# A change to a kernel

A Trainium2 kernel in Tile for eight cores. Each change is traced through the code before it is run; then its result is given, and at the end why.

## The inputs

From the reference program:

~~~python
kernel_name = 'mk_macaron_d1_jaxref_r8_27e66d'
~~~

The reference program's inputs, by name, type and shape, before any split over the cores:

~~~text
L0_attn_x: bfloat16 [8, 256, 256]
L0_attn_w_q: bfloat16 [256, 256]
L0_attn_w_k: bfloat16 [256, 256]
L0_attn_w_v: bfloat16 [256, 256]
L0_attn_w_o: bfloat16 [256, 256]
L0_attn_gate: bfloat16 [1]
L0_attn_memories: bfloat16 [4, 256, 256]
L0_attn_memory_norms: bfloat16 [4, 256]
L0_ffn_w_gate: bfloat16 [256, 64]
L0_ffn_w_shared_up: bfloat16 [256, 128]
L0_ffn_w_shared_down: bfloat16 [64, 256]
L0_ffn_w_up: bfloat16 [64, 256, 64]
L0_ffn_w_down: bfloat16 [64, 32, 256]
~~~

## The kernel

This version passes the check below.

~~~python
import concourse.tile as tile
from concourse import bass, mybir
from contextlib import ExitStack
BF = mybir.dt.bfloat16
F32 = mybir.dt.float32
ACT = mybir.ActivationFunctionType
OP = mybir.AluOpType
AX = mybir.AxisListType
GROUPS = [list(range(8))]
def input_shard_spec():
    return {"L0_attn_x": (("core_a", "core_b", "hbm"), None, None)}
class K:
    def __init__(self, tc, ins, outs):
        self.turn = 0
        self.tc, self.nc, self.outs = tc, tc.nc, outs
        self.ins = {k: v[tuple(slice(None) for _ in v.shape)] for k, v in ins.items()}
    def ps(self, shape, dtype=F32, name="ps", b=None):
        if b is None:
            k, self.turn = self.turn, (self.turn + 1) % 8
        else:
            k = (self.base + b) % 8
        return self.psum.tile(shape, dtype, name=name, tag=f"b{k}")
    def mm(self, out, lhsT, rhs, start, stop=True):
        return self.nc.tensor.matmul(out, lhsT, rhs, start=start, stop=stop, skip_group_check=True)
    def loads(self):
        nc, ins = self.nc, self.ins
        W = self.wp
        self.x0 = W.tile([128, 2, 256], BF, name="x0")
        nc.sync.dma_start(out=self.x0[:], in_=ins["L0_attn_x"].flatten_outer_dims().rearrange("(t p) c -> p t c", p=128))
        self.wg = W.tile([128, 2, 64], BF, name="wg")
        nc.scalar.dma_start(out=self.wg[:], in_=ins["L0_ffn_w_gate"].rearrange("(p j) e -> p j e", j=2))
        self.wut, self.wu, self.wd = [], [], []
        up = ins["L0_ffn_w_up"].rearrange("(a e) (p j) h -> a p e (j h)", a=2, j=4)
        for q in range(8):
            if q % 2 == 0:
                t2 = W.tile([128, 8, 4, 64], BF, name=f"wu{q}")
                for a in range(2):
                    nc.sync.dma_start(out=t2[64 * a:64 * a + 64].rearrange("p e j h -> p e (j h)"), in_=up[a, :, 4 * q:4 * q + 8, :])
            self.wut.append(t2[:, 4 * (q % 2):4 * (q % 2) + 4])
            self.wu.append(W.tile([128, 4, 2, 4, 32], BF, name=f"wr{q}"))
        self.wsu = W.tile([128, 4, 128], BF, name="wsu")
        for a in range(2):
            nc.sync.dma_start(out=self.wsu[64 * a:64 * a + 64], in_=ins["L0_ffn_w_shared_up"].rearrange("(p j) e -> p j e", j=4))
        self.wsd = W.tile([128, 256], BF, name="wsd")
        nc.vector.memset(self.wsd[64:128, :], 0.0)
        nc.sync.dma_start(out=self.wsd[0:64, :], in_=ins["L0_ffn_w_shared_down"])
        down = ins["L0_ffn_w_down"].rearrange("(a q e) h c -> a (e h) q c", a=2, e=4)
        for q in range(2):
            t = W.tile([128, 2, 4, 256], BF, name=f"wd{q}")
            for a in range(2):
                nc.sync.dma_start(out=t[:, a], in_=down[a, :, 4 * q:4 * q + 4, :])
            self.wd.append(t)
        self.wn = {n: W.tile([128, 2, 256], BF, name="n" + n) for n in ("w_q", "w_k", "w_v", "w_o")}
        for n in ("w_q", "w_k", "w_v"):
            self.load_weight(n)
        self.gate = W.tile([128, 1], BF, name="gate")
        nc.sync.dma_start(out=self.gate[:], in_=ins["L0_attn_gate"].unsqueeze(0).to_broadcast([128, 1]))
        self.nrm = W.tile([4, 256], BF, name="nrm")
        nc.sync.dma_start(out=self.nrm[:], in_=ins["L0_attn_memory_norms"])
        self.mem = W.tile([128, 4, 2, 256], BF, name="mem")
    def load_weight(self, n):
        pat = "(p t) c -> p t c" if n == "w_o" else "(t p) c -> p t c"
        self.nc.sync.dma_start(out=self.wn[n][:], in_=self.ins["L0_attn_" + n].rearrange(pat, p=128))
    def load_attention(self):
        self.load_weight("w_o")
        self.nc.sync.dma_start(out=self.mem[:], in_=self.ins["L0_attn_memories"].rearrange("m (t p) e -> p m t e", p=128))
    def relay(self, q):
        eng = self.nc.gpsimd if q in (1, 3, 5, 6, 7) else self.nc.vector
        for v in range(2):
            eng.tensor_copy(out=self.wu[q][:, :, v], in_=self.wut[q][:, :, :, 32 * v:32 * v + 32].rearrange("p e j h -> p j e h"))
    def consts(self):
        nc, C = self.nc, self.cp
        g = nc.gpsimd
        U32 = mybir.dt.uint32
        self.junk = C.tile([128, 512], BF, name="junk")
        nc.vector.memset(self.junk[:].bitcast(U32), 0x3C003C00)
        self.pid = nc.vector.partition_id()
        self.eps = C.tile([128, 1], F32, name="eps")
        nc.vector.memset(self.eps[:], 1e-5)
        self.eps4 = C.tile([128, 1], F32, name="eps4")
        nc.vector.memset(self.eps4[:], 4e-5)
        self.neg1 = C.tile([128, 1], F32, name="neg1")
        nc.vector.memset(self.neg1[:], -1.0)
        one = C.tile([128, 128], F32, name="one")
        g.memset(one[:], 1.0)
        self.ones32 = one
        self.mean32 = C.tile([128, 128], F32, name="mean32")
        nc.vector.memset(self.mean32[:], 1.0 / 256)
        self.id32 = C.tile([128, 128], F32, name="id32")
        g.affine_select(out=self.id32[:], in_=one[:], pattern=[[-1, 128]], compare_op=OP.is_equal, fill=0.0, base=0, channel_multiplier=1)
        tri = C.tile([8, 8], BF, name="tri")
        g.affine_select(out=tri[:], in_=one[0:8, 0:8], pattern=[[1, 8]], compare_op=OP.is_gt, fill=0.0, base=0, channel_multiplier=-1)
        self.id = C.tile([128, 128], BF, name="idb")
        g.tensor_copy(out=self.id[:], in_=self.id32[:])
        self.id2 = C.tile([128, 128], BF, name="id2")
        nc.vector.tensor_scalar_mul(out=self.id2[:], in0=self.id32[:], scalar1=2.0)
        self.um = C.tile([128, 257], BF, name="um")
        g.memset(self.um[:, 128:257], 1.0)
        g.affine_select(out=self.um[:, 0:128], in_=one[:], pattern=[[1, 128]], compare_op=OP.is_gt, fill=0.0, base=0, channel_multiplier=-1)
        self.onesb = self.um[:, 256:257]
        self.tri = tri
        self.wm = C.tile([32, 2, 256], BF, name="wm")
        self.negb = C.tile([128, 128], BF, name="negb")
        nc.vector.memset(self.negb[:], -1.0)
        self.hs = C.tile([128, 256], BF, name="hs")
        nc.vector.memset(self.hs[64:128, :], 0.0)
    def consts2(self):
        nc, C = self.nc, self.cp
        g = nc.gpsimd
        U32 = mybir.dt.uint32
        one = self.ones32
        NEG = -1.0e9
        zero = C.tile([128, 128], BF, name="zero")
        g.memset(zero[:], 0.0)
        self.mqk = C.tile([128, 128], BF, name="mqk")
        self.mkq = C.tile([128, 128], BF, name="mkq")
        g.affine_select(out=self.mqk[:], in_=zero[:], pattern=[[-1, 128]], compare_op=OP.is_ge, fill=NEG, base=0, channel_multiplier=1)
        g.affine_select(out=self.mkq[:], in_=zero[:], pattern=[[1, 128]], compare_op=OP.is_ge, fill=NEG, base=0, channel_multiplier=-1)
        self.aug = C.tile([128, 1], F32, name="aug")
        a4 = C.tile([128, 4], F32, name="a4")
        g.affine_select(out=a4[:], in_=one[:, 0:4], pattern=[[-32, 4]], compare_op=OP.is_equal, fill=0.0, base=-16, channel_multiplier=1)
        self.a4 = a4
        self.wqp = C.tile([128, 2, 16, 32], BF, name="wqp")
        g.memset(self.wqp[:].bitcast(U32), 0)
        self.wkp = C.tile([128, 2, 16, 32], BF, name="wkp")
        g.memset(self.wkp[:].bitcast(U32), 0)
        self.negm = [C.tile([128, n, 4, 32], BF, name=f"negm{k}") for k, n in enumerate((4, 2, 2))]
        for t in self.negm:
            g.memset(t[:].bitcast(U32), 0)
        self.vaug = C.tile([128, 2, 16, 17], BF, name="vaug")
        g.memset(self.vaug[:, :, :, 16], 1.0)
    def bank(self, dtype=F32, name="b", b=None):
        return self.ps([128, 512 if dtype == F32 else 1024], dtype, name=name, b=b)[:]
    def busy(self, p, n):
        for k in range(n):
            self.mm(p, self.id[:], self.junk[:, 0:p.shape[-1]], start=True)
    def warm(self, n):
        p = self.bank(name="wu")
        for k in range(n):
            self.mm(p, self.junk[:, 0:128], self.junk[:], start=(k == 0))
    def attn_weights(self, names, b=None):
        nc, C = self.nc, self.cp
        ps = {}
        for n in names:
            src = self.wn[n]
            q = self.bank(BF, name="wT", b=b)
            p = q[:, 0:512].rearrange("p (j c) -> p j c", j=2)
            for j in range(2):
                for t in range(2):
                    blk = src[:, t, j::2] if n != "w_o" else src[:, t, j * 128:(j + 1) * 128]
                    nc.tensor.transpose(p[:, j, t * 128:(t + 1) * 128], blk, self.id[:])
            if n == "w_v":
                self.nT = C.tile([128, 2, 4], BF, name="nT")
                self.nTs = C.tile([128, 2, 4], BF, name="nTs")
                for t in range(2):
                    nc.tensor.transpose(q[:, 512 + 4 * t:516 + 4 * t], self.nrm[:, t * 128:(t + 1) * 128], self.id[0:4, 0:4])
                norms = q[:, 512:520].rearrange("p (t m) -> p t m", t=2)
            ps[n] = p
        def evacuate():
            for n, p in ps.items():
                if n == "w_q":
                    self.wqT = C.tile([128, 2, 256], BF, name="wqT")
                    nc.scalar.activation(out=self.wqp[:, :, :, 0:16], in_=p.rearrange("p j (h d) -> p j h d", d=16), func=ACT.Copy, scale=0.25)
                    nc.scalar.copy(out=self.wqT[:], in_=p)
                elif n == "w_k":
                    nc.scalar.copy(out=self.wkp[:, :, :, 0:16], in_=p.rearrange("p j (h d) -> p j h d", d=16))
                elif n == "w_v":
                    self.wvT = C.tile([128, 2, 256], BF, name="wvT")
                    nc.scalar.copy(out=self.wvT[:], in_=p)
                    nc.scalar.copy(out=self.nT[:], in_=norms)
                    nc.scalar.activation(out=self.nTs[:], in_=norms, func=ACT.Copy, scale=1.0 / 256)
                else:
                    self.woT = C.tile([128, 2, 256], BF, name="woT")
                    nc.scalar.copy(out=self.woT[:].rearrange("p j (c t) -> p j t c", t=2), in_=p.rearrange("p j (t c) -> p j t c", t=2))
        return evacuate
    def gates(self):
        nc, C = self.nc, self.cp
        self.g = C.tile([128, 2], F32, name="g")
        nc.scalar.activation(out=self.g[:, 0:1], in_=self.gate[:], func=ACT.Exp, scale=-1.0)
        nc.scalar.activation(out=self.g[:, 1:2], in_=self.gate[:], func=ACT.Exp, scale=1.0)
    def finish_gates(self):
        nc = self.nc
        nc.vector.tensor_reduce(out=self.aug[:], in_=self.a4[:], axis=AX.X, op=OP.add)
        nc.vector.tensor_scalar_add(out=self.g[:], in0=self.g[:], scalar1=1.0)
        nc.vector.reciprocal(out=self.g[:], in_=self.g[:])
    def stats(self, x, t):
        nc, S = self.nc, self.sp
        if t == 0:
            self.st = S.tile([128, 2, 6], F32, name="st")
            self.mv = S.tile([128, 2, 2], F32, name="mv")
            self.rs = S.tile([128, 2], F32, name="rs")
        nc.vector.bn_stats(out=self.st[:, t, :], in_=x)
        nc.vector.bn_aggr(out=self.mv[:, t, :], in_=self.st[:, t, :])
    def rstd(self, t, eps=None):
        nc = self.nc
        nc.scalar.activation(out=self.rs[:, t:t + 1], in_=self.mv[:, t, 1:2], func=ACT.Ln, bias=(eps or self.eps)[:])
        nc.scalar.activation(out=self.rs[:, t:t + 1], in_=self.rs[:, t:t + 1], func=ACT.Exp, scale=-0.5)
    def xhat(self, out, x, mv, rs, t):
        self.nc.vector.tensor_scalar(out=out, in0=x, scalar1=mv[:, t, 0:1], scalar2=rs[:, t:t + 1], op0=OP.subtract, op1=OP.mult)
    def raw_transpose(self, x, first):
        nc, S = self.nc, self.sp
        if first:
            p = self.bank(BF, name="xr")
            for t in range(2):
                for j in range(2):
                    nc.tensor.transpose(p[:, 256 * j + 128 * t:256 * j + 128 * t + 128], x[:, t, j::2], self.id[:])
            xr = S.tile([128, 2, 256], BF, name="xr")
            nc.scalar.copy(out=xr[:], in_=p[:, 0:512].rearrange("p (j c) -> p j c", j=2))
            return xr
        xr = S.tile([128, 2, 256], F32, name="xr32")
        ps = [self.bank(name="xr") for t in range(2)]
        for t in range(2):
            for j in range(2):
                nc.tensor.transpose(ps[t][:, 128 * j:128 * j + 128], x[:, t, j::2], self.id32[:])
        for t in range(2):
            nc.scalar.copy(out=xr[:, :, t * 128:(t + 1) * 128], in_=ps[t][:, 0:256].rearrange("p (j c) -> p j c", j=2))
        return xr
    def norm_ffn(self, x):
        nc, S = self.nc, self.sp
        xnb = S.tile([128, 2, 256], BF, name="xnb")
        xT = S.tile([128, 4, 256], BF, name="xT")
        pb = [self.bank(BF, name="xTp") for t in range(2)]
        for t in range(2):
            self.xhat(xnb[:, t], x[t], self.mv, self.rs, t)
            for j in range(4):
                for a in range(2):
                    nc.tensor.transpose(pb[t][64 * a:64 * a + 64, 128 * j:128 * j + 128], xnb[:, t, j::4], self.id[:])
        for t in range(2):
            nc.scalar.copy(out=xT[:, :, t * 128:(t + 1) * 128], in_=pb[t][:, 0:512].rearrange("p (j c) -> p j c", j=4))
        self.nrs = S.tile([128, 2], F32, name="nrs")
        nc.gpsimd.tensor_scalar_mul(out=self.nrs[:], in0=self.rs[:], scalar1=-1.0)
        return xT
    def norm_attn(self, acc, x1):
        nc, S = self.nc, self.sp
        xn = [S.tile([128, 256], BF, name=f"xna{t}") for t in range(2)]
        xT = [S.tile([128, 2, 128], BF, name=f"xTa{t}") for t in range(2)]
        def hat(t):
            self.xhat(xn[t][:], acc[t], self.mv, self.rs, t)
        def half(t):
            nc.vector.tensor_scalar_mul(out=x1[:, t, :], in0=acc[t], scalar1=0.5)
        def transpose(t):
            p = self.bank(BF, name="xTp", b=7)
            for j in range(2):
                nc.tensor.transpose(p[:, 128 * j:128 * j + 128], xn[t][:, j::2], self.id[:])
            nc.scalar.copy(out=xT[t][:], in_=p[:, 0:256].rearrange("p (j c) -> p j c", j=2))
        return hat, half, transpose, xT
    def logits(self, xr, first, between=None):
        nc, S = self.nc, self.sp
        b = self.bank(name="gate")
        lg = b[:, 0:128].rearrange("p (t e) -> p t e", t=2)
        if first:
            self.ncs = self.cp.tile([128, 64], F32, name="ncs")
            for j in range(2):
                self.mm(b[:, 128:192], self.negb[:], self.wg[:, j, :], start=(j == 0))
        for t in range(2):
            for j in range(2):
                self.mm(lg[:, t, :], xr[:, j, t * 128:(t + 1) * 128] if first else xr[t][:, j, :], (self.wg if first else self.wg32)[:, j, :], start=(not first and t == 0 and j == 0))
        xT = between() if between else None
        if first:
            self.relay(0)
            self.relay(1)
            nc.vector.tensor_copy(out=self.ncs[:], in_=b[:, 128:192])
        z = S.tile([128, 2, 64], F32, name="z")
        for t in range(2):
            nc.vector.scalar_tensor_tensor(out=z[:, t, :], in0=self.ncs[:], scalar=self.mv[:, t, 0:1], in1=lg[:, t, :], op0=OP.mult, op1=OP.add)
        return (xT, z) if between else z
    def open_counts(self, li):
        allc = self.sp.tile([8, 64], BF, name=f"allc{li}")
        stack = ExitStack()
        cc = stack.enter_context(self.tc.collective(replica_groups=GROUPS, shared_outs=[allc[:]], sems=1))
        self.counts = (allc, stack, cc)
    def ffn(self, x, z, xT, li, out_dt, tail):
        nc, S = self.nc, self.sp
        first = li == 0
        allc, stack, cc = self.counts
        nrs = self.nrs
        banks = {}
        h = [S.tile([128, 2, 256], BF, name=f"h{kk}") for kk in range(8)]
        def up(kk):
            ps = [self.bank(name=f"up{a}") for a in range(2)]
            wu = self.wu[kk]
            for gv in range(2):
                for j in range(4):
                    for a in range(2):
                        r = slice(64 * a, 64 * a + 64)
                        self.mm(ps[a][:, 256 * gv:256 * gv + 256], wu[r, j, gv].rearrange("p e h -> p (e h)"), xT[r, j, :], start=(gv == 0 and j == 0), stop=(j == 3))
            banks[kk] = ps
        def silu(kk, direct=False):
            sg = S.tile([128, 2, 256], BF, name="sg", bufs=3)
            for a in range(2):
                nc.scalar.activation(out=sg[:, a], in_=banks[kk][a][:, 0:256], func=ACT.Silu)
                if direct:
                    nc.vector.tensor_mul(out=h[kk][:, a], in0=sg[:, a], in1=banks[kk][a][:, 256:512])
            if direct:
                return
            vb = S.tile([128, 2, 256], BF, name="vb", bufs=3)
            for a in range(2):
                nc.scalar.copy(out=vb[:, a], in_=banks[kk][a][:, 256:512])
            nc.vector.tensor_mul(out=h[kk][:], in0=sg[:], in1=vb[:])
        s = S.tile([128, 2, 64], F32, name="s")
        top = S.tile([128, 2, 8], F32, name="top")
        mask = S.tile([128, 2, 64], BF, name="mask")
        ws = S.tile([128, 2, 64], F32, name="ws")
        den = S.tile([128, 2], F32, name="den")
        w = S.tile([128, 2, 64], BF, name="w")
        for t in range(2):
            nc.vector.max(out=top[:, t, :], in_=z[:, t, :])
        for t in range(2):
            nc.vector.tensor_scalar(out=mask[:, t, :], in0=z[:, t, :], scalar1=top[:, t, 5:6], scalar2=None, op0=OP.is_ge)
        def count():
            cp = self.bank(name="cp")[0:1, 0:64]
            for t in range(2):
                self.mm(cp, self.onesb, mask[:, t, :], start=(t == 0))
            cnt = S.tile([1, 64], BF, name=f"cnt{li}")
            nc.vector.tensor_copy(out=cnt[:], in_=cp)
            inc = cc.remote_dma_broadcast_einops(allc[:], cnt[:], remote_sem=cc.sems[0], repeat="R p f -> S (R p) f")
            return inc
        if not first:
            inc = count()
            self.keep()
        for t in range(2):
            nc.scalar.activation(out=s[:, t, :], in_=z[:, t, :], func=ACT.Exp, scale=nrs[:, t:t + 1])
        nc.scalar.activation(out=s[:], in_=s[:], func=ACT.Ln, bias=1.0)
        nc.scalar.activation(out=s[:], in_=s[:], func=ACT.Exp, scale=-1.0)
        nc.scalar.preload_act_table_set("silu_and_others")
        up(0)
        if first:
            inc = count()
        if first:
            self.relay(2)
            self.relay(3)
            self.relay(5)
            self.relay(6)
        up(1)
        for t in range(2):
            nc.vector.scalar_tensor_tensor(out=ws[:, t, :], in0=z[:, t, :], scalar=top[:, t, 5:6], in1=s[:, t, :], op0=OP.is_ge, op1=OP.mult, accum_out=den[:, t:t + 1])
        nc.vector.reciprocal(out=den[:], in_=den[:])
        for t in range(2):
            nc.vector.tensor_scalar_mul(out=w[:, t, :], in0=ws[:, t, :], scalar1=den[:, t:t + 1])
        if first:
            self.relay(4)
        def position():
            self.pp, self.pw = pp, pw = [self.bank(name=n) for n in ("pp", "pw")]
            for a in range(2):
                e, c = slice(32 * a, 32 * a + 32), 256 * a
                self.mm(pp[0:32, c:c + 256], mask[:, 0, e], self.um[:, 0:256], start=(a == 0), stop=False)
                self.mm(pp[0:32, c + 128:c + 256], mask[:, 1, e], self.um[:, 0:128], start=False, stop=False)
                for t in range(2):
                    self.mm(pw[0:32, c + 128 * t:c + 128 * t + 128], w[:, t, e], self.id[:], start=(a == 0 and t == 0))
        if not first:
            position()
        up(2)
        silu(0, True)
        if first:
            position()
        pp, pw = self.pp, self.pw
        wbs = S.tile([128, 8, 2, 256], BF, name="wbs")
        def capacity():
            cc.wait_inc(cc.sems[0], inc, acquire=[allc[:]])
            stack.close()
            if tail is not None:
                tail(None, None)
            for a in range(2):
                self.mm(pp[0:32, 256 * a:256 * a + 256], allc[:, 32 * a:32 * a + 32], self.ind[:].to_broadcast([8, 256]), start=False)
            wm = self.wm
            nc.vector.scalar_tensor_tensor(out=wm[:].rearrange("e a c -> e (a c)"), in0=pp[0:32, :], scalar=128.0, in1=pws[:], op0=OP.is_lt, op1=OP.mult)
            for kk in range(8):
                (nc.gpsimd if kk in (1, 4, 7) else nc.sync).dma_start(out=wbs[:, kk].rearrange("p a c -> p (a c)"), in_=wm[4 * kk:4 * kk + 4].rearrange("e a c -> e (a c)").unsqueeze(1).to_broadcast([4, 32, 512]))
            if first:
                self.load_attention()
                self.consts2()
        if first:
            silu(1, True)
        pws = S.tile([32, 512], F32, name="pws")
        nc.scalar.copy(out=pws[:], in_=pw[0:32, :])
        if not first:
            capacity()
            silu(1, True)
        up(3)
        if first:
            self.relay(7)
            self.wg32 = self.cp.tile([128, 2, 64], F32, name="wg32")
            nc.gpsimd.tensor_copy(out=self.wg32[:], in_=self.wg[:])
            self.ind = self.cp.tile([8, 1], BF, name="ind")
            nc.vector.tensor_copy(out=self.ind[:], in_=self.tri[:, bass.ds(self.pid, 1)])
        silu(2, True)
        if first:
            capacity()
        up(4)
        def weigh(kk):
            (nc.gpsimd if not first and kk in (0, 2, 4) else nc.vector).tensor_mul(out=h[kk][:], in0=h[kk][:], in1=wbs[:, kk])
        silu(3, True)
        up(5)
        silu(4, True)
        up(6)
        weigh(0)
        silu(5)
        up(7)
        weigh(1)
        silu(6)
        weigh(2)
        self.base = self.turn
        sh = [self.bank(name=f"sh{a}") for a in range(2)]
        for j in range(4):
            for a in range(2):
                r = slice(64 * a, 64 * a + 64)
                self.mm(sh[a][0:64, 0:256], self.wsu[r, j, 64 * a:64 * a + 64], xT[r, j, :], start=(j == 0), stop=(j == 3))
        silu(7)
        weigh(3)
        if first:
            evacuate = self.attn_weights(["w_k", "w_q", "w_v"])
        acc = [self.bank(name=f"acc{t}")[:, 0:256] for t in range(2)]
        sgs = S.tile([64, 256], BF, name="sgs")
        nc.scalar.activation(out=sgs[:], in_=sh[1][0:64, 0:256], func=ACT.Silu)
        nc.scalar.preload_act_table_set("natural_log_exp_and_others")
        if first:
            self.gates()
            evacuate()
        nc.vector.tensor_mul(out=self.hs[0:64, :], in0=sgs[:], in1=sh[0][0:64, 0:256])
        if first:
            for t in range(2):
                self.mm(acc[t], self.id2[:], x[:, t, :], start=True, stop=False)
        def down(kk, t):
            for m in range(2):
                self.mm(acc[t], h[kk][:, m, t * 128:(t + 1) * 128], self.wd[kk // 4][:, m, kk % 4, :], start=(not first and kk == 0 and m == 0), stop=(kk == 7 and m == 1))
        for kk in range(4, 8):
            weigh(kk)
        y = S.tile([128, 2, 256], out_dt, name=f"y{li}")
        for t in range(2):
            for kk in range(8):
                down(kk, t)
                if kk == 2:
                    self.mm(acc[t], self.hs[:, t * 128:(t + 1) * 128], self.wsd[:], start=False, stop=False)
                if t == 1 and kk == 6 and first:
                    norm[2](0)
            if first:
                if t == 0:
                    pre = [self.ps([128, 4, 128], name="sc", b=k) for k in (0, 1, 4)]
                    blocks = self.mqk[:].unsqueeze(1).to_broadcast([128, 4, 128])
                    nc.vector.tensor_copy(out=pre[0][:], in_=blocks)
                if t == 1:
                    self.attn_weights(["w_o"], 5)()
                self.stats(acc[t], t)
                self.rstd(t, self.eps4)
                if t == 0:
                    self.finish_gates()
                    norm = self.norm_attn(acc, y)
                    norm[0](0)
                    norm[1](0)
                    for p in pre[1:]:
                        nc.scalar.copy(out=p[:], in_=blocks)
            else:
                nc.vector.scalar_tensor_tensor(out=y[:, t, :], in0=acc[t], scalar=0.5, in1=x[:, t, :], op0=OP.mult, op1=OP.add)
                tail(y, t)
        if first:
            return self.attention(norm, y, pre)
        return acc, y
    def attention(self, norm, x1, pre):
        nc, S = self.nc, self.sp
        hat, half, transpose, xT = norm
        ROWS = [slice(32 * j, 32 * j + 32) for j in range(4)]
        B2, B3, B4, B5, B6, B0, B1, B7 = range(8)
        q = [S.tile([128, 4, 128], BF, name=f"q{t}") for t in range(2)]
        k = [S.tile([128, 4, 128], BF, name=f"k{t}") for t in range(2)]
        qa = [S.tile([128, n, 128], BF, name=f"qa{c}") for c, n in enumerate((4, 2, 2))]
        pr = [[S.tile([128, 4, 128], BF, name=f"pr{c}{j}") for j in range(4)] for c in range(3)]
        loc = [S.tile([128, 16, 16], BF, name=f"loc{t}") for t in range(2)]
        sb, eb = {}, {}
        def project(w, t, b):
            p = self.ps([128, 4, 128], name="pj", b=b)
            for i in range(4):
                for j in range(2):
                    self.mm(p[:, i, :], w[:, j, 4 * i:4 * i + 4, :].rearrange("p a b -> p (a b)"), xT[t][:, j, :], start=(i == 0 and j == 0))
            return p
        def take(o, p, vector=False):
            if vector:
                nc.vector.tensor_scalar_add(out=o, in0=p, scalar1=self.aug[:])
            else:
                nc.scalar.activation(out=o, in_=p, func=ACT.Identity, bias=self.aug[:])
        def mask(into, c, j, b, m):
            p = self.ps([128, 4, 128], name="sc", b=b)
            into[c, j] = p
            o = p[:] if c == 0 else p[:, 1::2, :]
            n = 4 if c == 0 else 2
            self.mm(o, self.id[:], m[:].unsqueeze(1).to_broadcast([128, n, 128]), start=True, stop=False)
        def s_score(c, js):
            if c == 0:
                for i in range(4):
                    for j in js:
                        r = ROWS[j]
                        self.mm(sb[c, j][:, i, :], q[0][r, i, :], k[0][r, i, :], start=False)
                return
            for i in range(2):
                for kt in range(2):
                    for j in js:
                        r, e = ROWS[j], 2 * (c - 1) + i
                        self.mm(sb[c, j][:, 2 * i + kt, :], q[1][r, e, :], k[kt][r, e, :], start=False)
        def rowmax(c, js):
            for j in js:
                p = sb[c, j][:] if c == 0 else sb[c, j][:].rearrange("p (i a) b -> p i (a b)", i=2)
                nc.vector.tensor_reduce(out=self.negm[c][:, :, j, 16], in_=p, axis=AX.X, op=OP.max, negate=True)
        def fold(c, b):
            n = 4 if c == 0 else 2
            shared = not isinstance(b, int)
            p = b if shared else self.ps([128, n, 128], name="qa", b=b)
            self.mm(p[:, 0:n, :], self.id[:], q[0][:] if c == 0 else q[1][:, 2 * c - 2:2 * c, :], start=True, stop=False)
            for i in range(n):
                self.mm(p[:, i, :], self.negm[c][:, i].rearrange("p a b -> p (a b)"), self.id[:], start=False)
            return lambda: nc.scalar.copy(out=qa[c][:], in_=p[:, 0:n, :])
        def e_score(c, js, banks=None):
            if banks:
                for j, b in zip(js, banks):
                    eb[c, j] = self.ps([128, 4, 128], name="sc", b=b)
            for i in range(4 if c == 0 else 2):
                for kt in range(1 if c == 0 else 2):
                    for j in js:
                        r = ROWS[j]
                        self.mm(eb[c, j][:, i if c == 0 else 2 * i + kt, :], k[kt][r, i if c == 0 else 2 * (c - 1) + i, :], qa[c][r, i, :], start=(c < 2 and i == 0 and kt == 0))
        def exps(c, js):
            for j in js:
                nc.scalar.activation(out=pr[c][j][:], in_=eb[c, j][:], func=ACT.Exp)
        def affine(c):
            for j in range(4):
                blk = pr[c][j][:] if c == 0 else pr[c][j][:, 1::2, :]
                nc.gpsimd.affine_select(out=blk, in_=blk, pattern=[[0, 4 if c == 0 else 2], [1, 128]], compare_op=OP.is_ge, fill=0.0, base=0, channel_multiplier=-1)
        def values(c, av, start, js=range(4)):
            n = 4 if c == 0 else 2
            for j in js:
                for i in range(n):
                    h = 4 * (i if c == 0 else 2 * (c - 1) + i) + j
                    for kt in range(1 if c == 0 else 2):
                        self.mm(av[:, h, :], pr[c][j][:, i if c == 0 else 2 * i + kt, :], self.vaug[:, kt, h, :], start=(start and j == 0 and i == 0 and kt == 0))
        def divide(t, av, hs):
            rs = S.tile([128, 16], F32, name=f"rsum{t}")
            n = hs.stop - hs.start
            nc.vector.reciprocal(out=rs[:, hs], in_=av[:, hs, 16])
            nc.vector.tensor_mul(out=loc[t][:, hs, :], in0=av[:, hs, 0:16], in1=rs[:, hs].unsqueeze(2).to_broadcast([128, n, 16]))
        for j in range(3):
            sb[0, j] = pre[j]
        pk = project(self.wkp, 0, B5)
        take(k[0][:], pk[:], True)
        pq = project(self.wqp, 0, B4)
        hat(1)
        take(q[0][:], pq[:])
        half(1)
        mask(sb, 0, 3, B0, self.mqk)
        vp = self.ps([128, 2, 256], name="vpp", b=B5)
        def v_project(t):
            for j in range(2):
                self.mm(vp[:, t, :], xT[t][:, j, :], self.wvT[:, j, :], start=(t == 0 and j == 0))
        v_project(0)
        transpose(1)
        qf = self.ps([128, 2, 256], name="qf", b=B1)
        nc.scalar.copy(out=qf[:].rearrange("p a b -> p (a b)"), in_=self.um[:, 128:129].to_broadcast([128, 512]))
        s_score(0, range(4))
        pk = project(self.wkp, 1, B7)
        take(k[1][:], pk[:])
        pq = project(self.wqp, 1, B4)
        take(q[1][:], pq[:])
        xhl = [[S.tile([128, 256], BF, name=f"xhl{t}{k}") for k in range(2)] for t in range(2)]
        for t in range(2):
            nc.gpsimd.tensor_copy(out=xhl[t][0][:], in_=x1[:, t, :])
            nc.gpsimd.tensor_sub(out=xhl[t][1][:], in0=x1[:, t, :], in1=xhl[t][0][:])
        rowmax(0, range(4))
        for t in range(2):
            for m in range(2):
                for j in range(2):
                    self.mm(qf[:, m, t * 128:(t + 1) * 128], self.wqT[:, j, m * 128:(m + 1) * 128], xT[t][:, j, :], start=False)
        sig = S.tile([128, 2, 256], BF, name="sig")
        sums = S.tile([128, 2], F32, name="sums")
        em = S.tile([128, 2, 256], F32, name="em")
        nc.scalar.activation(out=em[:], in_=qf[:], func=ACT.Exp, bias=self.neg1[:])
        for d in range(2):
            nc.vector.scalar_tensor_tensor(out=sig[:, d, :], in0=em[:, d, :], scalar=1.0, in1=qf[:, d, :], op0=OP.min, op1=OP.max, accum_out=sums[:, d:d + 1])
        shl = [S.tile([128, 2], BF, name=f"shl{m}") for m in range(2)]
        nc.gpsimd.tensor_copy(out=shl[0][:], in_=sums[:])
        nc.gpsimd.tensor_sub(out=shl[1][:], in0=sums[:], in1=shl[0][:])
        v_project(1)
        nc.scalar.activation(out=self.vaug[:, :, :, 0:16], in_=vp[:].rearrange("p t (h d) -> p t h d", d=16), func=ACT.Copy, scale=self.g[:, 1:2])
        SB = [B7, B2, B3, B4]
        for j in range(4):
            mask(sb, 1, j, SB[j], self.mqk)
        s_score(1, range(4))
        fold(0, B6)()
        rowmax(1, [0, 1])
        rec = S.tile([128, 8], F32, name="rec")
        mx = S.tile([128, 1], F32, name="mx")
        we = S.tile([128, 4], F32, name="we")
        wsum = S.tile([128, 1], F32, name="wsum")
        coef = S.tile([128, 2, 4], BF, name="coef")
        wogs = [S.tile([128, 2, 64], BF, name=f"wog{m}") for m in range(2)]
        p = self.ps([128, 4, 128], name="sc", b=B0)
        eb[0, 2] = p
        self.busy(p[:].rearrange("p a b -> p (a b)"), 2)
        for j, b in ((0, B6), (1, B1), (3, B5)):
            eb[0, j] = self.ps([128, 4, 128], name="sc", b=b)
        e_score(0, range(4))
        rp = self.bank(name="rp", b=B7)
        rl = rp[:, 64:68]
        for t in range(2):
            for d in range(2):
                self.mm(rp[:, 4 * t:4 * t + 4], sig[:, d, t * 128:(t + 1) * 128], self.nT[:, d, :], start=(t == 0 and d == 0))
        for m in range(2):
            for d in range(2):
                self.mm(rl, shl[m][:, d:d + 1].to_broadcast([128, 128]), self.nTs[:, d, :], start=False)
        exps(0, [0, 1])
        rowmax(1, [2])
        nc.vector.tensor_reduce(out=mx[:], in_=rl, axis=AX.X, op=OP.max, negate=True)
        nc.vector.tensor_scalar_max(out=rec[:], in0=rp[:, 0:8], scalar1=1e-6)
        exps(0, [2])
        nc.scalar.activation(out=we[:], in_=rl, func=ACT.Exp, bias=mx[:], accum_out=wsum[:])
        rowmax(1, [3])
        SB = [B2, B3, B4, B7]
        p = self.ps([128, 4, 128], name="sc", b=B2)
        sb[2, 0] = p
        self.busy(p[:].rearrange("p a b -> p (a b)"), 1)
        self.mm(p[:, 1::2, :], self.id[:], self.mqk[:].unsqueeze(1).to_broadcast([128, 2, 128]), start=True, stop=False)
        mask(sb, 2, 1, B3, self.mqk)
        s_score(2, (0, 1))
        fold(1, B6)()
        exps(0, [3])
        affine(0)
        for j in (2, 3):
            mask(sb, 2, j, SB[j], self.mqk)
        s_score(2, (2, 3))
        rowmax(2, [0])
        nc.vector.reciprocal(out=rec[:], in_=rec[:])
        nc.vector.reciprocal(out=wsum[:], in_=wsum[:])
        rowmax(2, [1])
        nc.vector.tensor_scalar(out=we[:], in0=we[:], scalar1=wsum[:], scalar2=self.g[:, 0:1], op0=OP.mult, op1=OP.mult)
        rowmax(2, [2])
        nc.vector.tensor_mul(out=coef[:], in0=rec[:].rearrange("p (t m) -> p t m", t=2), in1=we[:].unsqueeze(1).to_broadcast([128, 2, 4]))
        rowmax(2, [3])
        EB = [B1, B0, B6, B5]
        e_score(1, (0, 1), EB[0:2])
        e_score(1, (2, 3), EB[2:4])
        exps(1, range(4))
        affine(1)
        self.open_counts(1)
        av0f = self.bank(name="av0", b=B2)
        av0 = av0f[:, 0:272].rearrange("p (h d) -> p h d", d=17)
        values(0, av0, True)
        wog = av0f[:, 384:512].rearrange("p (d e) -> p d e", d=2)
        for d in range(2):
            for t in range(2):
                self.mm(wog[:, d, :], self.wn["w_o"][:, t, d * 128:(d + 1) * 128], self.wg[:, t, :], start=False)
        cpn = []
        for t in range(2):
            p = self.ps([128, 4, 128], name="cpn", b=(B3, B4)[t])
            for m in range(4):
                self.mm(p[:, m, :], coef[:, t, m:m + 1].to_broadcast([128, 128]), self.id[:], start=(m == 0))
            cpn.append(p)
        fold(2, B7)()
        for j in range(4):
            mask(eb, 2, j, EB[j], self.mkq)
        e_score(2, range(4))
        cb = [S.tile([128, 4, 128], BF, name=f"cb{t}") for t in range(2)]
        sgc = [S.tile([128, 2, 4, 128], BF, name=f"sgc{t}") for t in range(2)]
        nc.vector.tensor_copy(out=cb[0][:], in_=cpn[0][:])
        nc.scalar.copy(out=cb[1][:], in_=cpn[1][:])
        exps(2, range(4))
        av1f = self.bank(name="av1", b=B3)
        av1 = av1f[:, 0:272].rearrange("p (h d) -> p h d", d=17)
        comb = [self.ps([128, 2, 128], name=f"comb{t}", b=(B7, EB[3])[t]) for t in range(2)]
        cT = [S.tile([128, 2, 128], BF, name=f"cT{t}") for t in range(2)]
        xr = [S.tile([128, 2, 2, 128], BF, name=f"xr{t}") for t in range(2)]
        ops = [self.bank(name="op", b=(B4, EB[2])[t]) for t in range(2)]
        def spread(t):
            for d in range(2):
                nc.vector.tensor_mul(out=sgc[t][:, d], in0=cb[t][:], in1=sig[:, d:d + 1, t * 128:(t + 1) * 128].to_broadcast([128, 4, 128]))
        def residual(t):
            for m in range(2):
                self.mm(ops[t][:, 0:256], self.id[:], xhl[t][m][:], start=(m == 0), stop=False)
        def turn(t, p):
            for m in range(2):
                for j in range(2):
                    nc.tensor.transpose(p[:, t, m, j, :], xhl[t][m][:, j::2], self.id[:])
        def memory(t, dts=range(2)):
            for dt in dts:
                for m in range(4):
                    for d in range(2):
                        self.mm(comb[t][:, dt, :], self.mem[:, m, d, dt * 128:(dt + 1) * 128], sgc[t][:, d, m, :], start=(dt == 0 and m == 0 and d == 0), stop=False)
        def locT(t, dt):
            self.mm(comb[t][:, dt, :], loc[t][:, 8 * dt:8 * dt + 8, :].rearrange("p a b -> p (a b)"), self.id[:], start=False)
        def plain_logits(t):
            for m in range(2):
                for j in range(2):
                    self.mm(lg[:, t, :], xr[t][:, m, j, :], self.wg[:, j, :], start=(t == 0 and m == 0 and j == 0), stop=False)
        def output(t):
            for dt in range(2):
                self.mm(ops[t][:, 0:256], cT[t][:, dt, :], self.woT[:, dt, :], start=False, stop=(dt == 1))
        def output_logits(t):
            for m in range(2):
                for dt in range(2):
                    self.mm(lg[:, t, :], cT[t][:, dt, :], wogs[m][:, dt, :], start=False)
        spread(0)
        divide(0, av0, slice(0, 16))
        spread(1)
        memory(0)
        values(1, av1, True)
        locT(0, 0)
        locT(0, 1)
        divide(1, av1, slice(0, 8))
        nc.vector.tensor_copy(out=cT[0][:], in_=comb[0][:])
        xp = self.ps([128, 2, 2, 2, 128], BF, name="xp", b=EB[0])
        for t in range(2):
            turn(t, xp)
        for t in range(2):
            nc.scalar.copy(out=xr[t][:], in_=xp[:, t])
        memory(1, (0,))
        values(2, av1, False)
        memory(1, (1,))
        locT(1, 0)
        divide(1, av1, slice(8, 16))
        residual(0)
        output(0)
        locT(1, 1)
        nc.scalar.copy(out=cT[1][:], in_=comb[1][:])
        nc.vector.tensor_copy(out=wogs[0][:], in_=wog)
        nc.vector.tensor_sub(out=wogs[1][:], in0=wog, in1=wogs[0][:])
        self.stats(ops[0][:, 0:256], 0)
        self.rstd(0)
        residual(1)
        lgf = self.bank(name="lg", b=EB[1])
        lg = lgf[:, 0:128].rearrange("p (t e) -> p t e", t=2)
        plain_logits(0)
        plain_logits(1)
        output(1)
        output_logits(0)
        output_logits(1)
        idle = self.bank(name="idle", b=B7)
        xn = [S.tile([128, 256], BF, name=f"xnb{t}") for t in range(2)]
        xT = S.tile([128, 4, 256], BF, name="xT")
        z = S.tile([128, 2, 64], F32, name="z")
        x2 = S.tile([128, 2, 256], F32, name="x2")
        self.nrs = S.tile([128, 2], F32, name="nrs")
        def norm(t):
            self.xhat(xn[t][:], ops[t][:, 0:256], self.mv, self.rs, t)
            p = self.bank(BF, name="xTp", b=(B3, B2)[t])
            for j in range(4):
                for a in range(2):
                    nc.tensor.transpose(p[64 * a:64 * a + 64, 128 * j:128 * j + 128], xn[t][:, j::4], self.id[:])
            nc.scalar.copy(out=xT[:, :, t * 128:(t + 1) * 128], in_=p[:, 0:512].rearrange("p (j c) -> p j c", j=4))
        def gate(t):
            nc.vector.scalar_tensor_tensor(out=z[:, t, :], in0=self.ncs[:], scalar=self.mv[:, t, 0:1], in1=lg[:, t, :], op0=OP.mult, op1=OP.add)
        self.stats(ops[1][:, 0:256], 1)
        self.rstd(1)
        norm(0)
        gate(0)
        self.busy(idle, 2)
        norm(1)
        gate(1)
        nc.gpsimd.tensor_scalar_mul(out=self.nrs[:], in0=self.rs[:], scalar1=-1.0)
        def keep():
            for t in range(2):
                nc.vector.tensor_copy(out=x2[:, t, :], in_=ops[t][:, 0:256])
        self.keep = keep
        self.turn = (self.base + B0) % 8
        return x2, xT, z
    def tail(self, y, t):
        nc = self.nc
        if y is None:
            self.every = [self.sp.tile([128, 8, 256], BF, name=f"every{k}") for k in range(2)]
            self.tail_stack = ExitStack()
            self.cc = self.tail_stack.enter_context(self.tc.collective(replica_groups=GROUPS, shared_outs=[e[:] for e in self.every], sems=2))
            return
        every = self.every[t]
        inc = self.cc.remote_dma_broadcast_einops(every[:], y[:, t, :], remote_sem=self.cc.sems[t], repeat="R p f -> S p R f")
        self.incs = getattr(self, "incs", []) + [inc]
        if t == 0:
            return
        out = self.outs[0][:, :, :].rearrange("r (t p) c -> p r t c", p=128)
        for k in range(2):
            self.cc.wait_inc(self.cc.sems[k], self.incs[k], acquire=[self.every[k][:]])
        self.tail_stack.close()
        for k in range(2):
            for q in range(2):
                eng = nc.sync if q == 0 else nc.scalar
                eng.dma_start(out=out[:, 4 * q:4 * q + 4, k, :], in_=self.every[k][:, 4 * q:4 * q + 4, :])
    def body(self):
        nc = self.nc
        nc.scalar.preload_act_table_set("natural_log_exp_and_others")
        self.open_counts(0)
        self.loads()
        self.consts()
        with self.tc.psum_pool(name="ps", bufs=1) as self.psum:
            self.warm(4)
            for t in range(2):
                self.stats(self.x0[:, t, :], t)
                self.rstd(t)
            xr = self.raw_transpose(self.x0, True)
            self.warm(2)
            xT = self.norm_ffn([self.x0[:, t, :] for t in range(2)])
            z = self.logits(xr, True)
            x2, xT, z = self.ffn(self.x0, z, xT, 0, F32, None)
            self.ffn(x2, z, xT, 1, BF, self.tail)
    def run(self):
        tc, nc = self.tc, self.nc
        with tc.sbuf_pool(name="w", bufs=1) as self.wp, tc.sbuf_pool(name="c", bufs=1) as self.cp, \
                tc.sbuf_pool(name="s", bufs=1) as self.sp:
            with tc.manual_schedule():
                self.body()
def kernel(tc, ins, outs):
    K(tc, ins, outs).run()
~~~

## The check

Each version is built for the chip and then run in the instruction-level simulator with its race detector on. The run must end, and the outputs must be finite and agree with the reference within bounds. A version can fail by a data race, a semaphore race, a deadlock, NaN or inf, wrong values, a read of memory that it has not written, or a refusal by the build. The simulator fills memory that was never written with NaN and refuses most reads of bytes that still belong to an earlier tile. Tile gives a tile its slot at its first write; tiles of one tag take their slots in the order in which the code first writes them, while other ready work may be reordered; a deadlock over slots is found when the kernel is built.

## Change 1, to the kernel above

~~~diff
--- before.py
+++ after.py
@@ -339,6 +339,24 @@
             nc.vector.tensor_scalar_mul(out=w[:, t, :], in0=ws[:, t, :], scalar1=den[:, t:t + 1])
         if first:
             self.relay(4)
+        wbs = S.tile([128, 8, 2, 256], BF, name="wbs")
+        def capacity():
+            cc.wait_inc(cc.sems[0], inc, acquire=[allc[:]])
+            stack.close()
+            if tail is not None:
+                tail(None, None)
+            for a in range(2):
+                self.mm(self.pp[0:32, 256 * a:256 * a + 256], allc[:, 32 * a:32 * a + 32], self.ind[:].to_broadcast([8, 256]), start=False)
+            wm = self.wm
+            nc.vector.scalar_tensor_tensor(out=wm[:].rearrange("e a c -> e (a c)"), in0=self.pp[0:32, :], scalar=128.0, in1=self.pws[:], op0=OP.is_lt, op1=OP.mult)
+            for kk in range(8):
+                (nc.gpsimd if kk in (1, 4, 7) else nc.sync).dma_start(out=wbs[:, kk].rearrange("p a c -> p (a c)"), in_=wm[4 * kk:4 * kk + 4].rearrange("e a c -> e (a c)").unsqueeze(1).to_broadcast([4, 32, 512]))
+            if first:
+                self.load_attention()
+                self.consts2()
+        def keep_weights():
+            self.pws = S.tile([32, 512], F32, name="pws")
+            nc.scalar.copy(out=self.pws[:], in_=self.pw[0:32, :])
         def position():
             self.pp, self.pw = pp, pw = [self.bank(name=n) for n in ("pp", "pw")]
             for a in range(2):
@@ -349,33 +367,15 @@
                     self.mm(pw[0:32, c + 128 * t:c + 128 * t + 128], w[:, t, e], self.id[:], start=(a == 0 and t == 0))
         if not first:
             position()
+            keep_weights()
+            capacity()
         up(2)
         silu(0, True)
         if first:
             position()
-        pp, pw = self.pp, self.pw
-        wbs = S.tile([128, 8, 2, 256], BF, name="wbs")
-        def capacity():
-            cc.wait_inc(cc.sems[0], inc, acquire=[allc[:]])
-            stack.close()
-            if tail is not None:
-                tail(None, None)
-            for a in range(2):
-                self.mm(pp[0:32, 256 * a:256 * a + 256], allc[:, 32 * a:32 * a + 32], self.ind[:].to_broadcast([8, 256]), start=False)
-            wm = self.wm
-            nc.vector.scalar_tensor_tensor(out=wm[:].rearrange("e a c -> e (a c)"), in0=pp[0:32, :], scalar=128.0, in1=pws[:], op0=OP.is_lt, op1=OP.mult)
-            for kk in range(8):
-                (nc.gpsimd if kk in (1, 4, 7) else nc.sync).dma_start(out=wbs[:, kk].rearrange("p a c -> p (a c)"), in_=wm[4 * kk:4 * kk + 4].rearrange("e a c -> e (a c)").unsqueeze(1).to_broadcast([4, 32, 512]))
-            if first:
-                self.load_attention()
-                self.consts2()
-        if first:
-            silu(1, True)
-        pws = S.tile([32, 512], F32, name="pws")
-        nc.scalar.copy(out=pws[:], in_=pw[0:32, :])
-        if not first:
-            capacity()
-            silu(1, True)
+        silu(1, True)
+        if first:
+            keep_weights()
         up(3)
         if first:
             self.relay(7)
@@ -389,7 +389,15 @@
         up(4)
         def weigh(kk):
             (nc.gpsimd if not first and kk in (0, 2, 4) else nc.vector).tensor_mul(out=h[kk][:], in0=h[kk][:], in1=wbs[:, kk])
+        sh = [self.bank(name=f"sh{a}") for a in range(2)]
+        for j in range(4):
+            for a in range(2):
+                r = slice(64 * a, 64 * a + 64)
+                self.mm(sh[a][0:64, 0:256], self.wsu[r, j, 64 * a:64 * a + 64], xT[r, j, :], start=(j == 0), stop=(j == 3))
         silu(3, True)
+        sgs = S.tile([64, 256], BF, name="sgs")
+        nc.scalar.activation(out=sgs[:], in_=sh[1][0:64, 0:256], func=ACT.Silu)
+        nc.vector.tensor_mul(out=self.hs[0:64, :], in0=sgs[:], in1=sh[0][0:64, 0:256])
         up(5)
         silu(4, True)
         up(6)
@@ -399,24 +407,16 @@
         weigh(1)
         silu(6)
         weigh(2)
-        self.base = self.turn
-        sh = [self.bank(name=f"sh{a}") for a in range(2)]
-        for j in range(4):
-            for a in range(2):
-                r = slice(64 * a, 64 * a + 64)
-                self.mm(sh[a][0:64, 0:256], self.wsu[r, j, 64 * a:64 * a + 64], xT[r, j, :], start=(j == 0), stop=(j == 3))
+        self.base = (self.turn + 6) % 8
         silu(7)
         weigh(3)
         if first:
             evacuate = self.attn_weights(["w_k", "w_q", "w_v"])
         acc = [self.bank(name=f"acc{t}")[:, 0:256] for t in range(2)]
-        sgs = S.tile([64, 256], BF, name="sgs")
-        nc.scalar.activation(out=sgs[:], in_=sh[1][0:64, 0:256], func=ACT.Silu)
         nc.scalar.preload_act_table_set("natural_log_exp_and_others")
         if first:
             self.gates()
             evacuate()
-        nc.vector.tensor_mul(out=self.hs[0:64, :], in0=sgs[:], in1=sh[0][0:64, 0:256])
         if first:
             for t in range(2):
                 self.mm(acc[t], self.id2[:], x[:, t, :], start=True, stop=False)
~~~

### Trace

1. The diff, hunk by hunk.
   - Hunk 1 moves `wbs` and `capacity()` up and makes the closure read `self.pp` and `self.pws`. A new `keep_weights()` allocates `pws` and copies `self.pw[0:32, :]` on ScalarE.
   - Hunk 2: with `not first`, `keep_weights()` and `capacity()` now run right after `position()`, before `up(2)`. With `first`, `silu(1, True)` then `keep_weights()` come before `up(3)`.
   - Hunk 3: the `sh` banks and their eight matmuls move to between `up(4)` and `silu(3)`. `sgs` and the write of `self.hs[0:64]` follow `silu(3)`.
   - Hunk 4: `self.base = (self.turn + 6) % 8`, and the old `sh`, `sgs` and `hs` lines go.

2. Names. Is `self.pp` or `self.pws` read before it is set, or stale? For li=0, `position()` runs after `up(2)`, `keep_weights()` before `up(3)`, and `capacity()` after `silu(2, True)`. For li=1 the order is position, keep, capacity. Both attributes are fresh at each call. `inc` is set by `count()` before either call. `self.ind` is written in li=0 before its `capacity()` and still lives in pool `c` for li=1. The names hold.

3. Bank rotation, li=0. Before `ffn`: warm b0, `xr` b1, warm b2, `xTp` b3 and b4, gate b5. Then:
   - up(0) b6,b7; `cp` b0; up(1) b1,b2; up(2) b3,b4; `pp` b5, `pw` b6; up(3) b7,b0; up(4) b1,b2.
   - Old: up(5) b3,b4; up(6) b5,b6; up(7) b7,b0; base 1; sh b1,b2; weights b3,b4,b5; acc b6,b7.
   - New: sh b3,b4; up(5) b5,b6; up(6) b7,b0; up(7) b1,b2; turn 3; base (3+6)%8 = 1; weights b3,b4,b5; acc b6,b7.

   The base is again 1, and acc again sits at offsets 5 and 6. The added 6 accounts for the two banks already taken.

4. Does each new tenant find its bank free without a cycle? Taking them in turn:
   - sh on b3,b4 follows up(2), whose readers in `silu(2, True)` come before `capacity()`.
   - up(5) on b5,b6 follows `pp`, last read by the VectorE instruction in `capacity()`, and `pw`, read by `keep_weights()`. Both are emitted before up(4).
   - up(6) on b7,b0 follows `silu(3, True)`, and up(7) on b1,b2 follows `silu(4, True)`, which precedes up(6).
   - `w_k` and `w_q` on b3,b4 follow the reads of `sh` by `sgs` and `hs`.

   Every releasing reader stands earlier in the code and needs only earlier work. No slot cycle appears.

5. Written-bits under the attention. `pre` uses offsets 0, 1 and 4, so b1, b2 and b5, and `s_score(0, ...)`, with `start=False`, adds onto engine-written masks where the bits are set. Does a new previous tenant break that?
   - The Trainium skill on PSUM says a first matmul clears the whole bank over the quadrants written, and that ScalarE and VectorE writes do not touch the bits.
   - b1,b2 formerly held sh, which covered only `[0:64, 0:256]`. Now up(7) covers 128 partitions and 512 columns: `gv=0, j=0` clears, and the remaining matmuls set both halves. The mask is added everywhere.
   - A masked score only feeds `rowmax`. The exponent uses the same `negm` through `fold`, and `affine(0)` zeroes the forbidden part, as it already does for the freshly masked j=3.
   - b5 still ends with `w_v` transposes, and b7, used by `qf`, still ends with acc after a full up tenant.

   The inherited state is equal, or fuller on b1 and b2, with no harm to the softmax.

6. Bank rotation, li=1. `self.turn = (1 + 5) % 8 = 6`: cp b6; up(0) b7,b0; up(1) b1,b2; pp b3, pw b4; up(2) b5,b6; up(3) b7,b0; up(4) b1,b2; sh b3,b4; up(5) b5,b6; up(6) b7,b0; up(7) b1,b2; acc b3,b4.
   - `ops` in b3 and b5 are read by `keep()` before `position()`.
   - sh replaces pp and pw after both were read. acc replaces sh after `hs` was written, and its `start=True` at kk=0, m=0 clears the old bits.

   No tenant meets a live one.

7. Early `capacity()` in li=1. Can the cores wait on each other for ever? `inc = count()` stands near the start, so each core's broadcast is issued before its own `cc.wait_inc`. Nothing in the broadcast needs up(2) or `silu(0)`. `stack.close()` still precedes `tail(None, None)`, so the collectives keep their order. The semaphore and its single increment are unchanged. The wait only comes sooner and stalls TensorE before up(2).

8. The matmuls in `capacity()` now follow `position()` directly. They accumulate into `pp`, quadrant 0, whose bits the two halves set; the last matmuls of `position()` go to `pw` in b4. The contraction over 8 rows starts at row 0, as do the full-height ones, and the skill has matmuls complete in program order. Meanwhile ScalarE reads b4 while TensorE writes b3, which are different banks. This closes.

9. `self.wm` and `wbs` in li=1. `wm` is rewritten earlier, but the li=0 DMAs out of it fed `weigh` long before, and Tile tracks the write-after-read. `wbs` takes its slot at the new DMAs' first write, after the li=0 `weigh(7)`. `wbs` is read by `weigh(0)` only after up(6). All eight slices are written by the kk loop.

10. Earlier shared path. `sgs` uses Silu between silu(3) and silu(4), while `silu_and_others` is loaded; the preload of the log set still comes after `silu(7)`. The copy in `keep_weights()` is a filler function of every set, by the skill's ScalarE page. `hs[64:128]` is zeroed in `consts()`. `hs[0:64]` of li=1 is written after the `down` reads of li=0. `tensor_mul` has one PSUM input, which VectorE allows.

11. Row tiles at the new neighbours. up(4) ends with rows 64–127 into b2, and sh starts with rows 0–63 into b3. Within sh the two row tiles use b3 and b4. up(5) then starts on b5. Among these neighbours no bank is shared by two row tiles.

12. Weighing. No step left a fault. The riskiest new access is the attention's fixed offsets over the rotated banks; `self.base = (self.turn + 6) % 8` gives 1 again and closes it. The early wait in li=1 is closed by `count()` standing before it. A pass is expected, with a small remainder for builder behaviour around the collective in its new place.

Verdict before the run: it passes the check (chance of passing: 90 in 100).

### Result

The version passed the check.

## Why change 1 passed

A near version deadlocked:

~~~text
concourse.bass_interp.DeadlockException: Deadlock detected!
Tile sc_627 (needed by I-646, InstTensorCopy from kernel.py::451) is waiting for a slot of tag 'b7' of pool 'ps' (bufs=1); all of that tag's slots are held by acc1_588.
If the tiles on a line above must be live at the same time, raise bufs= for their tag or give some of them another tag.
Core 0, ins I-665, InstTensorCopy from kernel.py::245 deadlocked waiting for instruction I-646, InstTensorCopy from kernel.py::451 to start in instruction I-665
Core 0, ins I-674, InstTensorCopy from kernel.py::174 deadlocked waiting for instruction I-665, InstTensorCopy from kernel.py::245 to start in instruction I-674
[cut]
~~~

From that version to this one:

~~~diff
--- before.py
+++ after.py
@@ -408,5 +408,5 @@
         silu(6)
         weigh(2)
-        self.base = self.turn
+        self.base = (self.turn + 6) % 8
         silu(7)
         weigh(3)
~~~

The pass turns on one line, `self.base = (self.turn + 6) % 8`. The attention takes banks at fixed offsets from `self.base`, while `acc` takes them by rotation. For li=0 the early `sh` leaves the turn at 3 after `up(7)`, so the three weight banks are b3 to b5 and `acc` is b6 and b7. The line gives base 1, so `pre`, at offsets 0, 1 and 4, lands on b1, b2 and b5, clear of `acc`.

The near version differs only there. Its base is 3, so `pre` lands on b3, b4 and b7, and offset 4 is the bank of `acc[1]`. The message names that pair: `sc_627` waits for `b7`, held by `acc1_588`. The blocked InstTensorCopy, at line 451, is the copy in `for p in pre[1:]`, counting on from line 408 in the hunk header above. It waits on ScalarE, and the copies queued behind it wait too (I-665 and I-674, by their line numbers the `xT` copy in `norm_attn` and the `w_o` evacuation). `acc[1]` is free only after its last readers, `hat(1)` and `half(1)`. `hat(1)` needs the result of `self.rstd(t, self.eps4)` with `t` at 1, which is ScalarE work behind that copy. The cycle closes at build.

The rule comes from code and message: with `bufs=1`, a tag's slot passes on only after the last access to its tile, read or write.

The trace in hindsight. Step 3 decided it: it recounted the rotation, found the turn at 3 and showed that the added 6 restores base 1 with `acc` on b6 and b7. Step 5 listed `pre` on b1, b2 and b5; the near run confirms that this separation is what matters. Step 4 tested the rotating tenants for slot cycles but did not trace the fixed offsets against `acc`. Step 7 misnames one mechanism: it has the wait stall TensorE, but `cc.wait_inc` itself executes nothing and holds no engine, and it is the `pp` matmuls reading `allc` that hold TensorE; its conclusion stands. The result settles the closing doubt about the collective's earlier place for the simulator; the chip was not run.

To carry over. When a change moves a rotating bank allocation across the line that saves the base for fixed offsets, recompute the base and check every fixed offset against the rotating tiles still live, including who must release them.
